# A change to a kernel

A Trainium2 kernel in raw Bass. Each change is traced through the code before it is run; then its result is given, and at the end why.

## The reference

~~~python
import numpy as np
import jax
import jax.numpy as jnp
def _softmax(x, axis=-1):
    return jax.nn.softmax(x, axis=axis)
def _gelu(x):
    return jax.nn.gelu(x, approximate=True)
def _silu(x):
    return jax.nn.silu(x)
def _sigmoid(x):
    return jax.nn.sigmoid(x)
def _layernorm(x, axis=-1, eps=1e-05):
    m = jnp.mean(x, axis=axis, keepdims=True)
    v = jnp.var(x, axis=axis, keepdims=True)
    return (x - m) / jnp.sqrt(v + eps)
def _scatter_add(tgt, idx, src, axis=0):
    return tgt.at[idx].add(src)
def _segment_sum(src, seg, n):
    return jax.ops.segment_sum(src, seg, n)
kernel_name = 'mk_adj_resnorm_d1_adj_r2_5c7c2e'
def setup_inputs(seed: int=0):
    np.random.seed(seed)
    _w = jnp.asarray
    def _rec_inputs():
        import jax
        import jax.numpy as jnp
        _gk = jax.random.key(seed)
        x = 7.22e-05 + 1 * jax.random.normal(jax.random.fold_in(_gk, 1), (1354, 512), jnp.float32)
        _a = jax.random.bernoulli(jax.random.fold_in(_gk, 2), 0.0014771, (1354, 1354))
        _a = jnp.logical_or(_a, jnp.swapaxes(_a, -1, -2))
        _a = jnp.logical_or(_a, jnp.eye(1354, dtype=bool))
        _af = _a.astype(jnp.float32)
        _d = jnp.maximum(_af.sum(-1), 1.0) ** (-0.5)
        _af = _af * _d[..., :, None] * _d[..., None, :]
        adj = _af
        return (x, adj)
    x, adj = _rec_inputs()
    def _L0_gnn_setup():
        import jax, jax.numpy as jnp
        import numpy as np
        N = 4096
        D = 512
        def adjacent_mat(adj):
            adj = adj + jnp.eye(adj.shape[0], dtype=adj.dtype)
            deg = jnp.sum(adj, axis=1)
            dinv = jnp.where(deg > 0, deg ** (-0.5), 0.0).astype(adj.dtype)
            return dinv[:, None] * adj * dinv[None, :]
        key = jax.random.key(seed)
        k1, k2 = jax.random.split(key)
        x = jax.random.normal(k1, (N, D), dtype=jnp.float32)
        Coefficient2 = 1e-08 * jnp.ones((N, N), dtype=jnp.float32)
        A = jax.random.uniform(k2, (N, N), dtype=jnp.float32)
        return {'x': x, 'Coefficient2': Coefficient2, 'A': A}
    _L0_gnn_all = _L0_gnn_setup()
    _L0_gnn_in = {k: v for k, v in _L0_gnn_all.items() if k in ()}
    del _L0_gnn_all
    return {'x': x, 'adj': adj}
def reference(x, adj):
    import jax
    import jax.numpy as jnp
    def _L0_gnn_ref(x, Coefficient2, A):
        import jax, jax.numpy as jnp
        import numpy as np
        N = 4096
        D = 512
        def adjacent_mat(adj):
            adj = adj + jnp.eye(adj.shape[0], dtype=adj.dtype)
            deg = jnp.sum(adj, axis=1)
            dinv = jnp.where(deg > 0, deg ** (-0.5), 0.0).astype(adj.dtype)
            return dinv[:, None] * adj * dinv[None, :]
        A_c = jax.lax.stop_gradient(A)
        adj = adjacent_mat((A_c + A_c.T) * 0.5)
        y = Coefficient2 @ adj
        y = y @ x
        return y
    x = _layernorm(x + _L0_gnn_ref(x, adj, adj), axis=-1)
    return x
_drawn_inputs = setup_inputs
def setup_inputs(seed=0):
    import zlib
    import numpy as np
    out = dict(_drawn_inputs(seed))
    spreads = {}
    factors = {}
    for name, (base, spread) in spreads.items():
        noise = np.random.default_rng([zlib.crc32(name.encode()), seed]).standard_normal(out[name].shape)
        drawn = base * np.exp(spread * noise) if base else spread * noise
        out[name] = jnp.asarray(drawn.astype(out[name].dtype))
    for name, factor in factors.items():
        out[name] = (out[name] * factor).astype(out[name].dtype)
    return out
~~~

## The kernel

This version passes the check below.

~~~python
import concourse.bass as bass
from concourse import mybir
from contextlib import ExitStack
def gcn_residual_layernorm_kernel(nc: bass.Bass, x: bass.AP, adj: bass.AP, adjt: bass.AP, out: bass.AP):
    fp32 = mybir.dt.float32
    f32r = mybir.dt.float32r
    ALU = mybir.AluOpType
    ACT = mybir.ActivationFunctionType
    P = 128
    N, D = x.shape
    NT = (N + P - 1) // P
    FULL = NT - 1
    T = FULL
    TAIL = N - FULL * P
    G1 = 8
    SW = G1 * P
    RW = N - SW
    CUT = 1270
    DH = D // 2
    DA = 352
    EPS = 1e-5
    BIG = 1e38
    NRING = 8
    NOWN = 2
    NX = 5
    NSLOT = 3
    HW2 = 768
    TW = 1408
    RP = 384
    NP = N + 2
    SPLIT = 64
    KH = FULL // 2
    DUP1 = 48
    DUP2 = TAIL - DUP1
    WARM, WARM2 = 8, 14
    LOADS = [0, 1, 2, 3, 4, 5, 6, 7, T, 8, 9]
    PASS1 = [0, 1, 2, 3, 4, 5, 6, 7, 8, T, 9]
    PASS2 = [T, 0, 1, 2, 3, 4, 5, 6, 7, 8, 9]
    FULLS = list(range(FULL))
    LAST_ACC = [10, 8, 9]
    U_ORDER = [*range(G1), *LAST_ACC]
    OUTS = [0, 1, 2, 3, 8, 9, T, 4, 5, 6, 7]
    EARLY = 4
    KY = 2
    NY = FULL // KY
    FT = D // P
    U_BANK = (0, 1, 2, 3)
    U_TURNED = {T: 4, 8: 5, 9: 6}
    TILE_BANK = (7, 0, 1, 2, 7, 3, 4)
    Y_BANK = (3, 4, 5, 6)
    Y_TURNED = {8: 0, 9: 1, T: 2}
    LAST = OUTS[-1]
    LAST_WIDE = 7
    LAST_BANK = (5, 6, 7)
    def rows(t):
        return TAIL if t == T else P
    def unit(i, h):
        return 2 * i + h + (NY if i >= EARLY else 0)
    def unit_y(j):
        return 2 * EARLY + j
    def position(i):
        return OUTS.index(i)
    def out_row(i):
        return min(i * P, N - P)
    def loaded(k):
        return LOADS.index(k)
    def u_slot(m):
        return (0, 1, T)[m - G1]
    def chunks(d):
        return ((P, 512), (0, P), (512, SW), (SW, N)) if d == 0 else ((0, SW), (SW, N))
    def s_count(d):
        return sum(len(chunks(j)) for j in range(d + 1))
    def first_pieces(k):
        return ((0, 128), (128, 256)) if k == 0 else ((0, 256),) if k == 1 else ()
    def hi_pieces(k):
        if k < 2:
            return ((256, 512), (512, SW))
        return ((0, 256), (256, SW)) if k < 3 else ((0, SW),)
    def lo_pieces(k):
        return ((0, 256), (256, SW)) if k == 0 else ((0, SW),)
    def count(pieces, k, c0):
        return sum(len(pieces(j)) for j in FULLS[:k]) + [c[0] for c in pieces(k)].index(c0) + 1
    def all_of(pieces, k):
        return count(pieces, k, pieces(k)[-1][0])
    ctx = ExitStack()
    with ctx:
        def sb(name, shape, dt=fp32):
            return ctx.enter_context(nc.sbuf_tensor(name, shape, dt))
        def sem(name):
            return ctx.enter_context(nc.semaphore(name))
        w_hi = sb("w_hi", [P, (NSLOT - 1) * SW + 3 * RP], f32r)
        w_lo = sb("w_lo", [P, (NSLOT - 1) * SW + 3 * RP], f32r)
        v_hi = sb("v_hi", [P, NT, D], f32r)
        v_lo = sb("v_lo", [P, NT, D], f32r)
        v_x = sb("v_x", [P, D], f32r)
        t_hi = sb("t_hi", [P, TW], f32r)
        t_lo = sb("t_lo", [P, TW], f32r)
        with nc.sbuf_tensor("ring_early", [P, NRING - NOWN, NP], fp32) as ring_early:
            pass
        u_hi = sb("u_hi", [P, G1, D], f32r)
        u_lo = sb("u_lo", [P, G1, D], f32r)
        xs = sb("xs", [P, NX, D])
        ring_own = sb("ring_own", [P, NOWN, NP])
        AT = sb("AT", [P, NT, NP])
        S2 = sb("S2", [P, FULL, RW + 2])
        ident2 = sb("ident2", [P, P])
        ident = sb("ident", [P, P])
        sums = sb("sums", [P, 3])
        deg = sb("deg", [P, NT])
        positive = sb("positive", [P, NT])
        power = sb("power", [P, NT])
        dinv = sb("dinv", [P, NT])
        mhalf = sb("mhalf", [P, 1])
        stats = sb("stats", [P, 2, 6])
        mv = sb("mv", [P, 2, 2])
        minus_mean = sb("minus_mean", [P, 1])
        rstd = sb("rstd", [P, 2])
        bank = [ctx.enter_context(nc.psum_tensor(f"bank{b}", [P, 512], fp32)) for b in range(8)]
        a_here = [sem(f"a_here{d}") for d in range(NT)]
        at_here = [sem(f"at_here{d}") for d in range(NT)]
        ca_here = [sem(f"ca_here{c}") for c in range(3)]
        ct_here = [sem(f"ct_here{c}") for c in range(3)]
        x_here = [sem(f"x_here{e}") for e in range(NX)]
        res_here = [sem(f"res_here{e}") for e in range(NX)]
        fills = sem("fills")
        zeroed = sem("zeroed")
        consts = sem("consts")
        diag_done = sem("diag_done")
        block_turned = sem("block_turned")
        block_here = sem("block_here")
        s_done = sem("s_done")
        pad_done = sem("pad_done")
        mask_done = sem("mask_done")
        pow_done = sem("pow_done")
        dinv_done = sem("dinv_done")
        x_hi_done = sem("x_hi_done")
        x_lo_done = sem("x_lo_done")
        w_first_done = sem("w_first_done")
        w_hi_done = sem("w_hi_done")
        w_lo_done = sem("w_lo_done")
        t_hi_done = sem("t_hi_done")
        t_lo_done = sem("t_lo_done")
        x_packed = sem("x_packed")
        t_packed = sem("t_packed")
        at_packed = sem("at_packed")
        u_packed = sem("u_packed")
        p1_done = sem("p1_done")
        p1_acc = sem("p1_acc")
        p2_done = sem("p2_done")
        p2_acc = sem("p2_acc")
        u_out_act = sem("u_out_act")
        u_out_dve = sem("u_out_dve")
        u_turned = sem("u_turned")
        y_acc = sem("y_acc")
        y_out_act = sem("y_out_act")
        y_out_dve = sem("y_out_dve")
        sum_done = sem("sum_done")
        u_hi_done = sem("u_hi_done")
        u_lo_done = sem("u_lo_done")
        w2_hi_done = sem("w2_hi_done")
        w2_lo_done = sem("w2_lo_done")
        h_hi_done = sem("h_hi_done")
        h_lo_done = sem("h_lo_done")
        h_done = sem("h_done")
        last_done = sem("last_done")
        res_done = sem("res_done")
        begun = sem("begun")
        added = sem("added")
        stats_done = sem("stats_done")
        eps_done = sem("eps_done")
        mean_done = sem("mean_done")
        minus_done = sem("minus_done")
        right_done = sem("right_done")
        rstd_done = sem("rstd_done")
        ln_done = sem("ln_done")
        ln_right = sem("ln_right")
        out_done = [sem(f"out_done{e}") for e in range(NX)]
        block = ctx.enter_context(nc.Block())
        def words(ap):
            return ap.bitcast(fp32)
        def x_uses(e):
            return len(range(e, NT, NX))
        def x_landed(d):
            return 16 * (d // NX + 1) + (16 if LOADS[d] == T else 0)
        def res_landed(j):
            return 16 * (j // NX + 1)
        def ring_strip(d, p, c0, c1):
            r = d % NRING
            return ring_own[:p, r, c0:c1] if r < NOWN else ring_early[:p, r - NOWN, c0:c1]
        def u_part(hi, m):
            if m < G1:
                return (u_hi if hi else u_lo)[:, m, :]
            return (v_hi if hi else v_lo)[:, u_slot(m), :]
        def u_sum(f):
            return S2[:, f, 0:RW]
        def y_sum(f):
            return S2[:, FT + f, 0:RW]
        def slot1(w, k, c0, c1):
            at = (k % NSLOT) * SW
            return w[:, at + c0:at + c1]
        def slot2(w, k):
            at = (NSLOT - 1) * SW + (k % 3) * RP
            return w[:, at:at + RW]
        def slot3(w, n):
            at = (n % 4) * HW2
            return w[:, at:at + HW2]
        def slot_k(w, i, k):
            at = (k % KH) * P
            return slot3(w, unit(i, k // KH))[:, at:at + P]
        def slot_y(w, k):
            at = (k % KY) * RP
            return slot3(w, unit_y(k // KY))[:, at:at + RW]
        @block.sync
        def _(sp):
            def load_x(d):
                k, e = LOADS[d], d % NX
                if d >= NX:
                    sp.wait_ge(x_hi_done, d - NX + 1)
                    sp.wait_ge(x_lo_done, d - NX + 1)
                load_rows(xs[:, e, :], x, k, x_here[e])
            def load_rows(dst, src, k, done):
                if k < FULL:
                    sp.dma_start(dst[0:P, :], src[k * P:(k + 1) * P, :]).then_inc(done, 16)
                else:
                    sp.dma_start(dst[0:SPLIT, :], src[k * P:k * P + SPLIT, :]).then_inc(done, 16)
                    sp.dma_start(dst[SPLIT:TAIL, :], src[k * P + SPLIT:N, :]).then_inc(done, 16)
            for c, (c0, c1) in enumerate(((0, 512), (512, SW), (SW, N))):
                sp.dma_start(ring_strip(0, P, c0, c1), adj[0:P, c0:c1]).then_inc(ca_here[c], 16)
            sp.dma_start(AT[:, 0, CUT:N], adjt[0:P, CUT:N]).then_inc(ct_here[2], 16)
            load_x(0)
            for d in range(1, NT):
                k = LOADS[d]
                if d >= NRING:
                    j = LOADS[d - NRING]
                    if j == T:
                        sp.wait_ge(t_hi_done, 1)
                        sp.wait_ge(t_lo_done, 1)
                    else:
                        sp.wait_ge(w_hi_done, all_of(hi_pieces, j))
                        sp.wait_ge(w_lo_done, all_of(lo_pieces, j))
                load_rows(ring_strip(d, P, 0, N), adj, k, a_here[d])
                load_rows(AT[:, k, 0:N], adjt, k, at_here[d])
                load_x(d)
            sp.dma_start(AT[:, 0, 0:P], adjt[0:P, 0:P]).then_inc(block_here, 16)
            def pack_high(hi, done):
                sp.dma_start(words(v_x[0:64, :]), words(hi[0:64, :])).then_inc(done, 16)
                sp.dma_start(words(v_x[64:TAIL, :]), words(hi[64:TAIL, :])).then_inc(done, 16)
            def pack_low(hi, lo, done):
                sp.dma_start(words(hi[TAIL:TAIL + DUP1, :]), words(lo[0:DUP1, :])).then_inc(done, 16)
                sp.dma_start(words(v_x[TAIL:TAIL + DUP2, :]), words(lo[DUP1:TAIL, :])).then_inc(done, 16)
            def pack_t(n, done):
                sp.wait_ge(t_hi_done, n)
                sp.wait_ge(t_lo_done, n)
                sp.dma_start(words(t_hi[TAIL:TAIL + DUP1, :N]), words(t_hi[0:DUP1, :N])).then_inc(done, 16)
                sp.dma_start(words(t_lo[TAIL:TAIL + DUP2, :N]), words(t_hi[DUP1:TAIL, :N])).then_inc(done, 16)
            def load_residual(j):
                r = out_row(OUTS[j])
                sp.dma_start(xs[:, j % NX, :], x[r:r + P, :]).then_inc(res_here[j % NX], 16)
            sp.wait_ge(x_hi_done, loaded(T) + 1)
            sp.wait_ge(x_lo_done, loaded(T) + 1)
            pack_high(v_hi[:, T, :], x_packed)
            pack_low(v_hi[:, T, :], v_lo[:, T, :], x_packed)
            pack_t(1, t_packed)
            sp.wait_ge(x_hi_done, NT)
            sp.wait_ge(x_lo_done, NT)
            for j in range(NX):
                load_residual(j)
            pack_t(2, at_packed)
            sp.wait_ge(u_hi_done, G1 + 1)
            pack_high(v_hi[:, u_slot(T), :], u_packed)
            sp.wait_ge(u_lo_done, G1 + 1)
            pack_low(v_hi[:, u_slot(T), :], v_lo[:, u_slot(T), :], u_packed)
            for j, i in enumerate(OUTS):
                r, e = out_row(i), j % NX
                sp.wait_ge(ln_done, j + 1)
                if i == LAST:
                    sp.wait_ge(ln_right, 1)
                if i == T:
                    n = position(T - 1)
                    sp.wait_ge(out_done[n % NX], 16 * (n // NX + 1))
                sp.dma_start(out[r:r + P, :], xs[:, e, :]).then_inc(out_done[e], 16)
                if j + NX < NT:
                    sp.wait_ge(out_done[e], 16 * (j // NX + 1))
                    load_residual(j + NX)
            for e in range(NX):
                sp.wait_ge(out_done[e], 16 * x_uses(e))
        @block.gpsimd
        def _(pool):
            nc.gpsimd.memset(ident2[:], 0.0).then_inc(fills, 1)
            nc.gpsimd.memset(mhalf[:], -0.5).then_inc(fills, 1)
            nc.gpsimd.memset(ident[:], 0.0).then_inc(fills, 1)
            pool.wait_ge(fills, 3)
            nc.gpsimd.affine_select(out=ident2[:], in_=ident2[:], compare_op=ALU.not_equal, fill=2.0, base=0,
                                    pattern=[[-1, P]], channel_multiplier=1).then_inc(consts, 1)
            nc.gpsimd.affine_select(out=ident[:], in_=ident[:], compare_op=ALU.not_equal, fill=1.0, base=0,
                                    pattern=[[-1, P]], channel_multiplier=1).then_inc(consts, 1)
            pool.wait_ge(consts, 2)
            for d in range(NT):
                k = LOADS[d]
                p, c = rows(k), k * P
                if d == 0:
                    pool.wait_ge(ca_here[0], 16)
                else:
                    pool.wait_ge(a_here[d], 16 if k < FULL else 32)
                eye = ident if d == 0 else ident2
                nc.gpsimd.tensor_tensor(ring_strip(d, p, c, c + p), ring_strip(d, p, c, c + p), eye[:p, :p],
                                        ALU.add).then_inc(diag_done, 1)
                pool.wait_ge(s_done, s_count(d))
                nc.gpsimd.tensor_tensor(power[:p, k:k + 1], deg[:p, k:k + 1], mhalf[:p, :],
                                        ALU.pow).then_inc(pow_done, 1)
            for i in range(NT):
                e = i % 2
                pool.wait_ge(mean_done, i + 1)
                nc.gpsimd.tensor_tensor(rstd[:, e:e + 1], mv[:, e, 1:2], mhalf[:, :],
                                        ALU.pow).then_inc(rstd_done, 1)
        def wait_slot1(eng, k):
            if k >= NSLOT:
                eng.wait_ge(p1_done, PASS1.index(k - NSLOT) + 1)
        def wait_slot2(eng, k):
            if k < 3:
                eng.wait_ge(p1_done, PASS1.index(FULL - 2) + 1)
            else:
                eng.wait_ge(p2_done, PASS2.index(k - 3) + 1)
        def wait_unit(eng, n):
            if n < 2:
                eng.wait_ge(p1_acc, G1)
            elif n < 4:
                eng.wait_ge(p2_acc, FT)
            else:
                eng.wait_ge(h_done, n - 3)
        def at_source(n):
            j = n - unit_y(0)
            if 0 <= j < NY:
                return AT[:, j * KY:(j + 1) * KY, SW:N]
            i, h = divmod(n if j < 0 else n - NY, 2)
            return AT[:, h * KH:(h + 1) * KH, i * P:(i + 1) * P]
        def at_part(w, n):
            if 0 <= n - unit_y(0) < NY:
                return slot3(w, n).rearrange("p (k c) -> p k c", c=RP)[:, :, 0:RW]
            return slot3(w, n)[:, 0:KH * P].rearrange("p (k c) -> p k c", c=P)
        def wait_u(eng, m):
            if m < G1:
                eng.wait_ge(p1_acc, m + 1)
            else:
                eng.wait_ge(u_turned, LAST_ACC.index(m) + 1)
        def last_sum(g):
            return bank[LAST_BANK[g]][:, 0:D if g == 0 else DH]
        def u_bank(m):
            return bank[m] if m < G1 else bank[U_TURNED[m]]
        @block.scalar
        def _(act):
            for c, (c0, c1) in enumerate(((P, 512), (512, SW), (SW, CUT))):
                act.dma_start(AT[:, 0, c0:c1], adjt[0:P, c0:c1]).then_inc(ct_here[c], 16)
            def x_high(d):
                k, e = LOADS[d], d % NX
                p = rows(k)
                act.wait_ge(x_here[e], x_landed(d))
                nc.scalar.activation(v_hi[:p, k, :], xs[:p, e, :], ACT.Copy).then_inc(x_hi_done, 1)
            def w_high(d):
                k = LOADS[d]
                act.wait_ge(dinv_done, d + 1)
                if k == T:
                    nc.scalar.activation(t_hi[:TAIL, :N], ring_strip(d, TAIL, 0, N), ACT.Copy,
                                         scale=dinv[:TAIL, k:k + 1]).then_inc(t_hi_done, 1)
                    return
                wait_slot1(act, k)
                for c0, c1 in hi_pieces(k):
                    nc.scalar.activation(slot1(w_hi, k, c0, c1), ring_strip(d, P, c0, c1), ACT.Copy,
                                         scale=dinv[:, k:k + 1]).then_inc(w_hi_done, 1)
            def w2_high(k):
                wait_slot2(act, k)
                nc.scalar.activation(slot2(w_hi, k), S2[:, k, 0:RW], ACT.Copy,
                                     scale=dinv[:, k:k + 1]).then_inc(w2_hi_done, 1)
            def u_high(m):
                p = rows(m)
                wait_u(act, m)
                nc.scalar.activation(u_part(True, m)[:p, :], u_bank(m)[:p, :], ACT.Copy,
                                     scale=dinv[:p, m:m + 1]).then_inc(u_hi_done, 1)
            def at_high(n):
                wait_unit(act, n)
                if n == 0:
                    act.wait_ge(block_here, 16)
                nc.scalar.activation(at_part(w_hi, n), at_source(n), ACT.Copy).then_inc(h_hi_done, 1)
            for d in range(NT):
                x_high(d)
                w_high(d)
            act.wait_ge(dinv_done, NT)
            for k in range(3):
                w2_high(k)
            for m in range(G1):
                u_high(m)
            w2_high(3)
            w2_high(4)
            act.wait_ge(p2_done, 1)
            nc.scalar.activation(t_hi[:TAIL, :N], AT[:TAIL, T, 0:N], ACT.Copy).then_inc(t_hi_done, 1)
            w2_high(5)
            at_high(0)
            w2_high(6)
            at_high(1)
            for k in range(7, FULL):
                w2_high(k)
            for f in range(0, FT, 2):
                act.wait_ge(p2_acc, f + 1)
                nc.scalar.activation(u_sum(f), bank[U_BANK[f]][:, 0:RW], ACT.Copy).then_inc(u_out_act, 1)
            at_high(2)
            for m in LAST_ACC:
                u_high(m)
            for n in range(3, unit(EARLY, 0) + 3):
                at_high(n)
            for f in range(0, FT, 2):
                act.wait_ge(y_acc, f + 1)
                nc.scalar.activation(y_sum(f), bank[Y_BANK[f]][:, 0:RW], ACT.Copy).then_inc(y_out_act, 1)
            for n in range(unit(EARLY, 0) + 3, unit(LAST, 1) + 1):
                at_high(n)
            e = position(LAST) % NX
            act.wait_ge(stats_done, NT + 1)
            nc.scalar.activation(xs[:, e, DH:D], last_sum(2), ACT.Copy).then_inc(right_done, 1)
            act.wait_ge(right_done, 1)
            act.wait_ge(minus_done, 1)
            nc.scalar.activation(xs[:, e, DA:D], xs[:, e, DA:D], ACT.Identity,
                                 bias=minus_mean[:, :]).then_inc(right_done, 1)
            act.wait_ge(right_done, 2)
            act.wait_ge(rstd_done, NT)
            nc.scalar.activation(xs[:, e, DA:D], xs[:, e, DA:D], ACT.Copy,
                                 scale=rstd[:, position(LAST) % 2:position(LAST) % 2 + 1]).then_inc(ln_right, 1)
        @block.vector
        def _(dve):
            nc.vector.memset(AT[:, :, N:N + 1], 0.0).then_inc(zeroed, 1)
            for tile in (t_hi, t_lo, v_hi[:, T, :], v_x):
                nc.vector.memset(words(tile[96:P, :]), 0.0).then_inc(zeroed, 1)
            def form_s(d):
                k = LOADS[d]
                p = rows(k)
                for c, (c0, c1) in enumerate(chunks(d)):
                    if c1 < N:
                        total = sums[:, c:c + 1] if d == 0 else ring_strip(d, p, N, N + 1)
                    else:
                        total = deg[:p, k:k + 1]
                        c1 = N + 1
                        dve.wait_ge(s_done, s_count(d) - 1)
                        if d == 0:
                            nc.vector.tensor_scalar(ring_strip(0, P, N, N + 1), sums[:, 0:1], sums[:, 1:2],
                                                    sums[:, 2:3], ALU.add, ALU.add).then_inc(pad_done, 1)
                            dve.wait_ge(pad_done, 1)
                            dve.wait_ge(zeroed, 1)
                    other = AT[:p, k, c0:c1]
                    if d == 0:
                        piece = max(0, c - 1)
                        dve.wait_ge(ca_here[piece], 16)
                        dve.wait_ge(ct_here[piece], 32 if piece == 2 else 16)
                        if c == 1:
                            dve.wait_ge(diag_done, 1)
                            dve.wait_ge(block_turned, 1)
                            other = bank[1][:, 0:P]
                    else:
                        dve.wait_ge(diag_done, d + 1)
                        dve.wait_ge(a_here[d], 16 if k < FULL else 32)
                        dve.wait_ge(at_here[d], 16 if k < FULL else 32)
                    dst = S2[:, k, c0 - SW:c1 - SW] if c0 >= SW and k < FULL else ring_strip(d, p, c0, c1)
                    nc.vector.scalar_tensor_tensor(dst, ring_strip(d, p, c0, c1), 1.0, other, ALU.mult, ALU.add,
                                                   accum_out=total).then_inc(s_done, 1)
            def mask(d):
                k = LOADS[d]
                p = rows(k)
                dve.wait_ge(s_done, s_count(d))
                nc.vector.tensor_scalar(positive[:p, k:k + 1], deg[:p, k:k + 1], 0.0, None,
                                        ALU.is_gt).then_inc(mask_done, 1)
            def x_low(d):
                k, e = LOADS[d], d % NX
                p = rows(k)
                dve.wait_ge(x_hi_done, d + 1)
                nc.vector.tensor_tensor(v_lo[:p, k, :], xs[:p, e, :], words(v_hi[:p, k, :]),
                                        ALU.subtract).then_inc(x_lo_done, 1)
            def inverse(d):
                k = LOADS[d]
                p = rows(k)
                dve.wait_ge(pow_done, d + 1)
                dve.wait_ge(mask_done, d + 1)
                nc.vector.tensor_scalar(dinv[:p, k:k + 1], power[:p, k:k + 1], BIG, positive[:p, k:k + 1],
                                        ALU.min, ALU.mult).then_inc(dinv_done, 1)
            def w_first(d):
                dve.wait_ge(dinv_done, d + 1)
                for c0, c1 in first_pieces(d):
                    nc.vector.tensor_scalar(slot1(w_hi, d, c0, c1), ring_strip(d, P, c0, c1), dinv[:, d:d + 1], None,
                                            ALU.mult).then_inc(w_first_done, 1)
            def w_low(d):
                k = LOADS[d]
                if k == T:
                    dve.wait_ge(t_hi_done, 1)
                    nc.vector.scalar_tensor_tensor(t_lo[:TAIL, :N], ring_strip(d, TAIL, 0, N), dinv[:TAIL, k:k + 1],
                                                   words(t_hi[:TAIL, :N]), ALU.mult,
                                                   ALU.subtract).then_inc(t_lo_done, 1)
                    return
                wait_slot1(dve, k)
                for c0, c1 in lo_pieces(k):
                    if c0 == 0 and first_pieces(k):
                        dve.wait_ge(w_first_done, all_of(first_pieces, k))
                    if c1 > 256:
                        dve.wait_ge(w_hi_done, all_of(hi_pieces, k))
                    nc.vector.scalar_tensor_tensor(slot1(w_lo, k, c0, c1), ring_strip(d, P, c0, c1),
                                                   dinv[:, k:k + 1], words(slot1(w_hi, k, c0, c1)), ALU.mult,
                                                   ALU.subtract).then_inc(w_lo_done, 1)
            def w2_low(k):
                wait_slot2(dve, k)
                dve.wait_ge(w2_hi_done, k + 1)
                nc.vector.scalar_tensor_tensor(slot2(w_lo, k), S2[:, k, 0:RW], dinv[:, k:k + 1],
                                               words(slot2(w_hi, k)), ALU.mult,
                                               ALU.subtract).then_inc(w2_lo_done, 1)
            def u_low(m):
                p = rows(m)
                dve.wait_ge(u_hi_done, U_ORDER.index(m) + 1)
                nc.vector.scalar_tensor_tensor(u_part(False, m)[:p, :], u_bank(m)[:p, :], dinv[:p, m:m + 1],
                                               words(u_part(True, m)[:p, :]), ALU.mult,
                                               ALU.subtract).then_inc(u_lo_done, 1)
            def at_low(n):
                wait_unit(dve, n)
                if n == 0:
                    dve.wait_ge(block_here, 16)
                dve.wait_ge(h_hi_done, n + 1)
                nc.vector.tensor_tensor(at_part(w_lo, n), at_source(n), words(at_part(w_hi, n)),
                                        ALU.subtract).then_inc(h_lo_done, 1)
            def residual(j):
                i, e = OUTS[j], j % NX
                b = Y_TURNED[i] if i >= G1 else TILE_BANK[i]
                dve.wait_ge(res_here[e], res_landed(j))
                dve.wait_ge(sum_done, j + 1)
                nc.vector.tensor_tensor(xs[:, e, :], bank[b][:, :], xs[:, e, :], ALU.add).then_inc(res_done, 1)
                dve.wait_ge(res_done, j + 1)
                nc.vector.bn_stats(stats[:, j % 2, :], xs[:, e, :]).then_inc(stats_done, 1)
            def add_eps(g, n):
                dve.wait_ge(stats_done, n)
                nc.vector.tensor_scalar(stats[:, g, 2:3], stats[:, g, 2:3], EPS * D, None,
                                        ALU.add).then_inc(eps_done, 1)
            def mean_variance(j, st):
                dve.wait_ge(eps_done, j + 1)
                nc.vector.bn_aggr(mv[:, j % 2, :], st).then_inc(mean_done, 1)
                dve.wait_ge(mean_done, j + 1)
            def normalise(j):
                g = j % 2
                add_eps(g, j + 1)
                mean_variance(j, stats[:, g, :])
                dve.wait_ge(rstd_done, j + 1)
                nc.vector.tensor_scalar(xs[:, j % NX, :], xs[:, j % NX, :], mv[:, g, 0:1], rstd[:, g:g + 1],
                                        ALU.subtract, ALU.mult).then_inc(ln_done, 1)
            for d in range(NT):
                form_s(d)
                mask(d)
                if d >= 2:
                    w_low(d - 1)
                inverse(d)
                if d < 2:
                    w_first(d)
                x_low(d)
                if d == 0:
                    w_low(0)
            w_low(NT - 1)
            dve.wait_ge(dinv_done, NT)
            for k in range(3):
                w2_low(k)
            for m in range(G1):
                u_low(m)
            w2_low(3)
            w2_low(4)
            dve.wait_ge(p2_done, 1)
            dve.wait_ge(t_hi_done, 2)
            nc.vector.tensor_tensor(t_lo[:TAIL, :N], AT[:TAIL, T, 0:N], words(t_hi[:TAIL, :N]),
                                    ALU.subtract).then_inc(t_lo_done, 1)
            w2_low(5)
            at_low(0)
            w2_low(6)
            at_low(1)
            for k in range(7, FULL):
                w2_low(k)
            for f in range(1, FT, 2):
                dve.wait_ge(p2_acc, f + 1)
                nc.vector.tensor_copy(u_sum(f), bank[U_BANK[f]][:, 0:RW]).then_inc(u_out_dve, 1)
            at_low(2)
            for m in LAST_ACC:
                u_low(m)
            at_low(3)
            for j in range(EARLY):
                at_low(2 * j + 4)
                residual(j)
                at_low(2 * j + 5)
                normalise(j)
            for n in range(2 * EARLY + 4, unit(EARLY, 0) + 3):
                at_low(n)
            for f in range(1, FT, 2):
                dve.wait_ge(y_acc, f + 1)
                nc.vector.tensor_copy(y_sum(f), bank[Y_BANK[f]][:, 0:RW]).then_inc(y_out_dve, 1)
            n = unit(EARLY, 0) + 3
            at_low(n)
            residual(4)
            at_low(n + 1)
            normalise(4)
            residual(5)
            at_low(n + 2)
            normalise(5)
            residual(6)
            normalise(6)
            at_low(n + 3)
            residual(7)
            normalise(7)
            at_low(n + 4)
            residual(8)
            normalise(8)
            residual(9)
            normalise(9)
            z = position(LAST)
            e = z % NX
            left = xs[:, e, 0:DH]
            dve.wait_ge(res_here[e], res_landed(z))
            dve.wait_ge(begun, 1)
            dve.wait_ge(last_done, 1)
            nc.vector.tensor_tensor(last_sum(2), last_sum(0)[:, DH:D], xs[:, e, DH:D], ALU.add).then_inc(added, 1)
            nc.vector.tensor_tensor(left, last_sum(0)[:, 0:DH], left, ALU.add).then_inc(res_done, 1)
            dve.wait_ge(res_done, NT)
            dve.wait_ge(last_done, 2)
            nc.vector.tensor_tensor(left, last_sum(1), left, ALU.add).then_inc(res_done, 1)
            dve.wait_ge(res_done, NT + 1)
            nc.vector.bn_stats(stats[:, 0, :], left).then_inc(stats_done, 1)
            add_eps(0, NT)
            dve.wait_ge(last_done, 3)
            nc.vector.bn_stats(stats[:, 1, :], last_sum(2)).then_inc(stats_done, 1)
            dve.wait_ge(stats_done, NT + 1)
            mean_variance(z, stats[:, :, :])
            mean = mv[:, z % 2, 0:1]
            nc.vector.tensor_scalar(minus_mean[:, :], mean, -1.0, None, ALU.mult).then_inc(minus_done, 1)
            dve.wait_ge(right_done, 1)
            dve.wait_ge(rstd_done, NT)
            nc.vector.tensor_scalar(xs[:, e, 0:DA], xs[:, e, 0:DA], mean, rstd[:, z % 2:z % 2 + 1],
                                    ALU.subtract, ALU.mult).then_inc(ln_done, 1)
        @block.tensor
        def _(pe):
            def warm_up(n):
                for _ in range(n):
                    nc.tensor.matmul(bank[0][:, 0:P], ident2[:, :], ident2[:, :], start=True, stop=True)
            def product(dst, hi, lo, v_high, v_low, first, last):
                nc.tensor.matmul(dst, hi, v_high, start=first, stop=False)
                nc.tensor.matmul(dst, hi, v_low, start=False, stop=False)
                return nc.tensor.matmul(dst, lo, v_high, start=False, stop=last)
            def packed_product(dst, col, m, s, first, last, c0=0, c1=D):
                nc.tensor.matmul(dst, t_hi[:, col:col + m], v_hi[:, s, c0:c1], start=first, stop=False)
                return nc.tensor.matmul(dst, t_lo[:, col:col + m], v_x[:, c0:c1], start=False, stop=last)
            def product_t(dst, hi, lo, v_high, v_low, f, first, last):
                c = slice(f * P, (f + 1) * P)
                nc.tensor.matmul(dst, v_high[:, c], hi, start=first, stop=False)
                nc.tensor.matmul(dst, v_high[:, c], lo, start=False, stop=False)
                return nc.tensor.matmul(dst, v_low[:, c], hi, start=False, stop=last)
            def packed_product_t(dst, s, f, first, last):
                c = slice(f * P, (f + 1) * P)
                nc.tensor.matmul(dst, v_hi[:, s, c], t_hi[:, SW:N], start=first, stop=False)
                return nc.tensor.matmul(dst, v_x[:, c], t_lo[:, SW:N], start=False, stop=last)
            def turn(b, p, part, r):
                for f in range(FT):
                    ins = nc.tensor.transpose(bank[b][:p, f * P:(f + 1) * P], part(f)[:, r:r + p], ident[:, :])
                return ins
            pe.wait_ge(consts, 1)
            warm_up(WARM)
            pe.wait_ge(consts, 2)
            pe.wait_ge(diag_done, 1)
            nc.tensor.transpose(bank[1][:, 0:P], ring_strip(0, P, 0, P), ident[:, :]).then_inc(block_turned, 1)
            warm_up(WARM2)
            for n, k in enumerate(PASS1):
                first, last = n == 0, n == NT - 1
                if k == T:
                    pe.wait_ge(zeroed, 5)
                    pe.wait_ge(x_packed, 64)
                    pe.wait_ge(t_packed, 32)
                    for m in range(G1):
                        ins = packed_product(bank[m][:, :], m * P, P, T, first, last)
                    ins.then_inc(p1_done, 1)
                    continue
                if last:
                    pe.wait_ge(x_lo_done, loaded(k) + 1)
                    pe.wait_ge(w_hi_done, all_of(hi_pieces, k))
                    pe.wait_ge(w_lo_done, all_of(lo_pieces, k))
                    for m in range(G1):
                        product(bank[m][:, :], slot1(w_hi, k, m * P, m * P + P), slot1(w_lo, k, m * P, m * P + P),
                                v_hi[:, k, :], v_lo[:, k, :], first, last).then_inc(p1_acc, 1)
                    continue
                pe.wait_ge(x_hi_done, loaded(k) + 1)
                for m in range(G1):
                    for c0, c1 in first_pieces(k):
                        if c0 == m * P:
                            pe.wait_ge(w_first_done, count(first_pieces, k, c0))
                    for c0, c1 in hi_pieces(k):
                        if c0 == m * P:
                            pe.wait_ge(w_hi_done, count(hi_pieces, k, c0))
                    nc.tensor.matmul(bank[m][:, :], slot1(w_hi, k, m * P, m * P + P), v_hi[:, k, :],
                                     start=first, stop=False)
                pe.wait_ge(x_lo_done, loaded(k) + 1)
                for m in range(G1):
                    nc.tensor.matmul(bank[m][:, :], slot1(w_hi, k, m * P, m * P + P), v_lo[:, k, :],
                                     start=False, stop=False)
                for c0, c1 in lo_pieces(k):
                    pe.wait_ge(w_lo_done, count(lo_pieces, k, c0))
                    for m in range(c0 // P, c1 // P):
                        ins = nc.tensor.matmul(bank[m][:, :], slot1(w_lo, k, m * P, m * P + P), v_hi[:, k, :],
                                               start=False, stop=False)
                ins.then_inc(p1_done, 1)
            for n, k in enumerate(PASS2):
                first, last = n == 0, n == NT - 1
                if k < FULL:
                    pe.wait_ge(w2_hi_done, k + 1)
                    pe.wait_ge(w2_lo_done, k + 1)
                for f in range(FT):
                    dst = bank[U_BANK[f]][:, 0:RW]
                    if k == T:
                        pe.wait_ge(u_lo_done, U_BANK[f] + 1)
                        ins = packed_product_t(dst, T, f, first, last)
                    else:
                        ins = product_t(dst, slot2(w_hi, k), slot2(w_lo, k), v_hi[:, k, :], v_lo[:, k, :], f,
                                        first, last)
                    if last:
                        ins.then_inc(p2_acc, 1)
                if not last:
                    ins.then_inc(p2_done, 1)
            def second(i, k, dst, first, last, c0=0, c1=D):
                return product(dst, slot_k(w_hi, i, k), slot_k(w_lo, i, k), u_part(True, k)[:, c0:c1],
                               u_part(False, k)[:, c0:c1], first, last)
            def half(i, h):
                pe.wait_ge(h_hi_done, unit(i, h) + 1)
                pe.wait_ge(h_lo_done, unit(i, h) + 1)
                for k in range(h * KH, (h + 1) * KH):
                    if i == 0:
                        pe.wait_ge(u_lo_done, U_ORDER.index(k) + 1)
                    ins = second(i, k, bank[TILE_BANK[i]][:, :], k == 0, False)
                ins.then_inc(h_done, 1)
            def tail(i):
                packed_product(bank[TILE_BANK[i]][:, :], i * P, P, u_slot(T), False, True).then_inc(sum_done, 1)
            pe.wait_ge(u_lo_done, G1)
            half(0, 0)
            pe.wait_ge(consts, 2)
            pe.wait_ge(u_out_act, FT // 2)
            pe.wait_ge(u_out_dve, FT // 2)
            for m in LAST_ACC:
                turn(U_TURNED[m], rows(m), u_sum, (m - G1) * P).then_inc(u_turned, 1)
            half(0, 1)
            half(1, 0)
            pe.wait_ge(u_packed, 64)
            pe.wait_ge(at_packed, 32)
            tail(0)
            half(1, 1)
            tail(1)
            for i in range(2, EARLY):
                half(i, 0)
                half(i, 1)
                tail(i)
            for j in range(NY):
                pe.wait_ge(h_hi_done, unit_y(j) + 1)
                pe.wait_ge(h_lo_done, unit_y(j) + 1)
                for k in range(j * KY, (j + 1) * KY):
                    for f in range(FT):
                        ins = product_t(bank[Y_BANK[f]][:, 0:RW], slot_y(w_hi, k), slot_y(w_lo, k),
                                        u_part(True, k), u_part(False, k), f, k == 0, False)
                ins.then_inc(h_done, 1)
            for f in range(FT):
                packed_product_t(bank[Y_BANK[f]][:, 0:RW], u_slot(T), f, False, True).then_inc(y_acc, 1)
            pe.wait_ge(res_done, position(0) + 1)
            half(EARLY, 0)
            pe.wait_ge(res_done, EARLY)
            pe.wait_ge(y_out_act, FT // 2)
            pe.wait_ge(y_out_dve, FT // 2)
            for i in (8, 9, T):
                turn(Y_TURNED[i], P, y_sum, out_row(i) - SW).then_inc(sum_done, 1)
            half(EARLY, 1)
            tail(EARLY)
            for i in range(EARLY + 1, LAST):
                half(i, 0)
                half(i, 1)
                tail(i)
            pe.wait_ge(h_hi_done, unit(LAST, 1) + 1)
            pe.wait_ge(h_lo_done, unit(LAST, 1) + 1)
            pe.wait_ge(res_done, position(EARLY) + 1)
            nc.tensor.matmul(last_sum(2), slot_k(w_hi, LAST, 0), u_hi[:, 0, DH:D], start=True,
                             stop=False).then_inc(begun, 1)
            for k in range(LAST_WIDE):
                ins = second(LAST, k, last_sum(0), k == 0, k == LAST_WIDE - 1)
            ins.then_inc(last_done, 1)
            for g in (1, 2):
                c0 = (g - 1) * DH
                if g == 2:
                    pe.wait_ge(added, 1)
                for k in range(LAST_WIDE, FULL):
                    second(LAST, k, last_sum(g), g == 1 and k == LAST_WIDE, False, c0, c0 + DH)
                packed_product(last_sum(g), LAST * P, P, u_slot(T), False, True, c0,
                               c0 + DH).then_inc(last_done, 1)
_INS = ["x", "adj"]
def kernel(**inputs):
    import numpy as _np
    import concourse.bacc as _bacc
    from concourse import mybir as _mybir
    from concourse.bass_utils import run_bass_kernel_spmd as _run
    nc = _bacc.Bacc("TRN2", target_bir_lowering=False, num_devices=1)
    arrays, args = {}, []
    laid = {"x": inputs["x"], "adj": inputs["adj"], "adjt": _np.asarray(inputs["adj"]).T}
    for name in ("x", "adj", "adjt"):
        a = _np.ascontiguousarray(laid[name])
        arrays[f"in_{name}"] = a
        args.append(nc.dram_tensor(f"in_{name}", a.shape, _mybir.dt.from_np(a.dtype), kind="ExternalInput").ap())
    shape = inputs["x"].shape
    args.append(nc.dram_tensor("out", shape, _mybir.dt.from_np(_np.dtype("float32")), kind="ExternalOutput").ap())
    gcn_residual_layernorm_kernel(nc, *args)
    r = _run(nc, [arrays], core_ids=[0])
    return r.results[0]["out"]
~~~

## The check

Each version is built for the chip and then run in the instruction-level simulator with its race detector on. The run must end, and the outputs must be finite and agree with the reference within bounds. A version can fail by a data race, a semaphore race, a deadlock, NaN or inf, wrong values, a read of memory that it has not written, or a refusal by the build. The simulator fills memory that was never written with NaN and refuses most reads of bytes that still belong to an earlier tile. The race detector takes semaphore waits and drains, with what follows from them, as order. Queue order serves between TensorE's matmuls and transposes, except in the row-tile case below; on another engine it does not order a compute instruction's write after an earlier compute instruction's read, whatever the distance. It also counts as data races, when nothing orders them, two engines on one PSUM bank and 32-partition quadrant, reads included; two matmuls from different row tiles of one tiling mode into one bank and quadrant; and two Pool instructions in which different Q7 cores both read or both write the same 16 partitions, the cores being counted from each operand's start partition. A wait on an engine's compute instruction covers its earlier compute instructions. Most reads of SBUF or PSUM bytes last written under another tensor's name are refused, padding included.

## Change 1, to the kernel above

~~~diff
--- before.py
+++ after.py
@@ -639,6 +639,13 @@
                 nc.tensor.matmul(dst, hi, v_high, start=first, stop=False)
                 nc.tensor.matmul(dst, hi, v_low, start=False, stop=False)
                 return nc.tensor.matmul(dst, lo, v_high, start=False, stop=last)
+            def row_halves(w, v):
+                for m in range(G1):
+                    for r0, g in ((0, m), (P // 2, (m + G1 // 2) % G1)):
+                        r = slice(r0, r0 + P // 2)
+                        ins = nc.tensor.matmul(bank[g][:, :], w[r, g * P:(g + 1) * P], v[r, :], start=False,
+                                               stop=False)
+                return ins
             def packed_product(dst, col, m, s, first, last, c0=0, c1=D):
                 nc.tensor.matmul(dst, t_hi[:, col:col + m], v_hi[:, s, c0:c1], start=first, stop=False)
                 return nc.tensor.matmul(dst, t_lo[:, col:col + m], v_x[:, c0:c1], start=False, stop=last)
@@ -678,6 +685,15 @@
                     for m in range(G1):
                         product(bank[m][:, :], slot1(w_hi, k, m * P, m * P + P), slot1(w_lo, k, m * P, m * P + P),
                                 v_hi[:, k, :], v_lo[:, k, :], first, last).then_inc(p1_acc, 1)
+                    continue
+                if n > 2:
+                    pe.wait_ge(x_hi_done, loaded(k) + 1)
+                    pe.wait_ge(w_hi_done, all_of(hi_pieces, k))
+                    row_halves(slot1(w_hi, k, 0, SW), v_hi[:, k, :])
+                    pe.wait_ge(x_lo_done, loaded(k) + 1)
+                    row_halves(slot1(w_hi, k, 0, SW), v_lo[:, k, :])
+                    pe.wait_ge(w_lo_done, all_of(lo_pieces, k))
+                    row_halves(slot1(w_lo, k, 0, SW), v_hi[:, k, :]).then_inc(p1_done, 1)
                     continue
                 pe.wait_ge(x_hi_done, loaded(k) + 1)
                 for m in range(G1):
~~~

### Trace

1. The diff, hunk by hunk.
 - Hunk 1 adds `row_halves(w, v)`. It issues 16 matmuls: for each `m` in 0..7, one over partitions 0..63 into `bank[m]`, and one over partitions 64..127 into `bank[(m + 4) % 8]`. All have `start=False, stop=False`.
 - Hunk 2 adds a branch `if n > 2` in the first pass. It waits on `x_hi_done`, `w_hi_done`, `x_lo_done` and `w_lo_done`, calls `row_halves` three times, and increments `p1_done` once on the last matmul.

2. Which trips take the branch. `PASS1` is [0..8, T, 9], with N = 1354, P = 128, NT = 11, FULL = T = 10 and TAIL = 74. Trips n = 0, 1, 2 (k = 0, 1, 2) keep the old path. Trip n = 9 is T and trip n = 10 is `last`; both `continue` earlier. The branch therefore runs for n = 3..8, k = 3..8, six trips.

3. Operands. `slot1(w_hi, k, 0, SW)` is columns `(k % 3) * 1024` to `+1024`, a [128, 1024] f32r view. `w[r, g*128:(g+1)*128]` is [64, 128], and `v[r, :]` is [64, 512]. Both start at partition 0 or both at 64. The output is [128, 512] fp32, exactly one 2 KiB bank. Start partitions 0 and 64 are legal row positions, and 512 columns is within the limit. Shapes are sound.

4. Is each product complete? For bank 4, the upper rows come at m = 0 (`(0 + 4) % 8`) and the lower rows at m = 4, both with columns 512..639. For bank 0, the lower rows come at m = 0 and the upper at m = 4. For bank 3, the lower rows come at m = 3 and the upper at m = 7. Every bank gets both halves once per call, and three calls give hi·hi, hi·lo and lo·hi. In exact order the sum equals the full 128-row product.

5. Are the accumulate bits set? At n = 0 the first matmul of each bank has `start=first` true over all 128 output partitions and 512 columns, so later `start=False` writes add. No new group is opened in the branch. If the adds landed one after another, the values would be right.

6. Are the inputs waited for? For k = 3, `hi_pieces(3)` is `((0, SW),)`, so `all_of(hi_pieces, 3)` counts k=0:4, since `hi_pieces(0)` and `hi_pieces(1)` are `((256, 512), (512, SW))`. That figure needs correction: each of those has 2 pieces, and k = 2 has 2 as well, so the count is 2+2+2+1 = 7. For k = 8 it is 12. ScalarE increments once per piece, so 7 is reached when strip 3 is written. `all_of(lo_pieces, 3)` is 2+1+1+1 = 5, matched by `w_low`. `first_pieces` is empty for k ≥ 2, so no wait is lost by skipping `w_first_done`.

7. Slot reuse and the semaphore count. `wait_slot1` for k = 6 waits `p1_done` ≥ `PASS1.index(3) + 1` = 4. Trips 0, 1, 2 give 3 and the branch at n = 3 gives 4, attached to the final matmul. A wait on an engine's compute instruction covers its earlier compute instructions, so the row-tile-0 reads before it are included. One increment per trip remains, so no deadlock or semaphore race comes from here.

8. Are two matmuls from different row tiles ever unordered in one bank and quadrant? A 64-row operand at partition 0 uses row tile 0; one at partition 64 uses row tile 64. Both are of one tiling mode, 64 rows by 128 columns. Issue order of the first call at n = 3:
 - m = 0: tile 0 → bank 0, tile 64 → bank 4
 - m = 1: tile 0 → bank 1, tile 64 → bank 5
 - m = 2: tile 0 → bank 2, tile 64 → bank 6
 - m = 3: tile 0 → bank 3, tile 64 → bank 7
 - m = 4: tile 0 → bank 4, tile 64 → bank 0
 The neighbours in one trip of the loop use different banks, which is evidently what the stagger of four buys. Bank 4, however, is written by tile 64 at m = 0 and by tile 0 at m = 4, over all four quadrants.

9. What orders those two writes? Between them stand only matmuls of the same function: no wait, no drain, no increment. The check lets queue order serve between TensorE's matmuls and transposes except across row tiles of one tiling mode in one bank and quadrant. The Trainium skill's PSUM page says different row tiles must not access one bank at the same time, that the ISA does not restrict it, and that software must synchronise them; it reports collisions or silently wrong sums. The tensor engine page reports matmuls starting and ending in program order, yet it also shows row tiles overlapping in flight, and a distance of seven instructions is not a semaphore. The pair stays unordered.

10. The other places. Bank 0 pairs tile 0 at m = 0 with tile 64 at m = 4. Bank 3 is written by tile 64 at m = 7 and by tile 0 at m = 3 of the next call; the wait on `x_lo_done` between them concerns VectorE's work, possibly long finished, and does not wait for a matmul. The same pairs repeat in all eighteen calls. PSUM readers of the first-pass sums in these banks come after `p1_acc` from the last trip, which covers earlier matmuls.

11. Weighing. Operands, counts, accumulate bits and slot reuse hold. The finding is the unordered pair on bank 4 in the first call of trip n = 3, with its fellows on every bank. It depends on no schedule, since no edge exists at all. The forecast is a data race reported between the two row tiles' writes; the remaining doubt is whether the detector treats four staggered steps as enough separation.

Verdict before the run: it fails with a data race (chance of passing: 11 in 100).

### Result

The version failed with a data race.

~~~text
PsumBankConflict: PSUM bank conflict (core 0): PE WRITE(bank4) and the earlier PE WRITE(bank4) both use PSUM bank 4, partitions 0-31, and nothing orders them: the earlier instruction is PE instruction #97 and engine PE is only synchronized with PE instructions through #47. PSUM collision: two Tensor Engine matmuls from different row tiles (stationary operands at SBUF partitions 64 and 0, tiling mode 64x128) write the same PSUM bank quadrant (partitions 0-127 and 0-127) without ordering. The PE array runs different row tiles of one tiling mode concurrently; on trn2 this is NRT error 1004 (PSUM_COLLISION) at 4 or more fp32 columns per matmul and silently wrong sums at 1-2 columns.
Prior Instruction I-1040 :  PE Matmult out=[dt.float32@bank4_set:[[512, 128], [1, 512]]] in=[dt.float32r@v_hi_set+361984:[[5632, 64], [1, 512]], dt.float32r@w_hi_set+205312:[[3200, 64], [1, 128]]] start_tensor_calc=False stop_tensor_calc=False tile_size=(64, 128) tile_position=(64, 0) 
Current Instruction I-1047 :  PE Matmult out=[dt.float32@bank4_set:[[512, 128], [1, 512]]] in=[dt.float32r@v_hi_set+1536:[[5632, 64], [1, 512]], dt.float32r@w_hi_set+512:[[3200, 64], [1, 128]]] start_tensor_calc=False stop_tensor_calc=False tile_size=(64, 128) tile_position=(0, 0) 
~~~

## Trying a fix

Steps 8 and 9 found it. I-1040, PE #97, is row tile 64's write of bank4 at m = 0; I-1047 is row tile 0's at m = 4. PE is synchronized only through #47, so each change of row tile on a bank needs a semaphore wait.

~~~diff
--- before.py
+++ after.py
@@ -147,4 +147,5 @@
         p1_done = sem("p1_done")
         p1_acc = sem("p1_acc")
+        halved = sem("halved")
         p2_done = sem("p2_done")
         p2_acc = sem("p2_acc")
@@ -640,6 +641,10 @@
                 nc.tensor.matmul(dst, hi, v_low, start=False, stop=False)
                 return nc.tensor.matmul(dst, lo, v_high, start=False, stop=last)
-            def row_halves(w, v):
-                for m in range(G1):
+            def row_halves(w, v, c):
+                for s in range(G1):
+                    m = (s + c % 2 * (G1 // 2)) % G1
+                    if s == G1 // 2:
+                        ins.then_inc(halved, 1)
+                        pe.wait_ge(halved, c + 1)
                     for r0, g in ((0, m), (P // 2, (m + G1 // 2) % G1)):
                         r = slice(r0, r0 + P // 2)
@@ -690,9 +695,10 @@
                     pe.wait_ge(x_hi_done, loaded(k) + 1)
                     pe.wait_ge(w_hi_done, all_of(hi_pieces, k))
-                    row_halves(slot1(w_hi, k, 0, SW), v_hi[:, k, :])
+                    c = 3 * (n - 3)
+                    row_halves(slot1(w_hi, k, 0, SW), v_hi[:, k, :], c)
                     pe.wait_ge(x_lo_done, loaded(k) + 1)
-                    row_halves(slot1(w_hi, k, 0, SW), v_lo[:, k, :])
+                    row_halves(slot1(w_hi, k, 0, SW), v_lo[:, k, :], c + 1)
                     pe.wait_ge(w_lo_done, all_of(lo_pieces, k))
-                    row_halves(slot1(w_lo, k, 0, SW), v_hi[:, k, :]).then_inc(p1_done, 1)
+                    row_halves(slot1(w_lo, k, 0, SW), v_hi[:, k, :], c + 2).then_inc(p1_done, 1)
                     continue
                 pe.wait_ge(x_hi_done, loaded(k) + 1)
~~~

Each call waits once, after eight matmuls, before the row tiles exchange banks. Alternating the starting half keeps every bank with its tile from one call to the next, across trips too, so 18 waits cover every exchange. The count c + 1 runs from 1 to 18 with one increment each, and p1_done stays on a matmul without another increment. The remaining risk is the passage between 64-row and full-array matmuls, which are different tiling modes; it seems small. Chance of passing: 90 in 100.

The patched version passed the check.

The run confirms that a wait on `halved` at each exchange of banks satisfies the check; the patched version was not run on a chip. The patch cures the fault and keeps the row tiles paired, but gives up overlap between a call's two halves. "needs a semaphore wait" is too narrow: the check also takes drains as order. The alternating start and the wait were not tested apart.

## Why change 1 failed

The rule that decides the case is the check's: queue order serves between TensorE's matmuls and transposes, except between two from different row tiles of one tiling mode into one bank and quadrant. The Trainium skill's PSUM page likewise leaves that ordering to software.

Before the change, each first-pass product took all 128 rows in one matmul. No second row tile wrote these banks, so queue order was enough.

On a chip the hazard class is real: the page measured error 1004 or silently wrong sums. Whether writes seven issues apart overlap was not run. The tensor engine page reports matmuls starting and ending in program order, so harm at this distance is unclear.

The trace in hindsight. Step 9 decided it, on the pair that step 8 had listed.

Step 6 first says "counts k=0:4". The true count for k = 0 is 2, and the same step corrects itself to 2+2+2+1 = 7. Its other counts hold: 12 at k = 8, and 5 for the low pieces. The six trips, eighteen calls and distance of seven also recount correctly.

The result settles the doubt in step 11 about "four staggered steps": the detector gave the distance of seven matmuls no credit. The patched version keeps the stagger and adds the missing wait.

To carry over. When a contraction is split over row tiles, list for each PSUM bank and quadrant which row tiles write it. Staggering the banks in issue order is not a wait; a semaphore wait or a drain must order the two writes wherever a bank and quadrant pass from one row tile to another of the same tiling mode. Starting each round with the assignment that the last one ended on is one way to need no such order between rounds.
